# A change to a kernel

A Trainium2 kernel in Tile. Each change is traced through the code before it is run; then its result is given, and at the end why.

## The inputs

From the reference program:

~~~python
kernel_name = 'mk_xattn_ffn_d2_seqx_r4_5add20'
~~~

The reference program's inputs, by name, type and shape:

~~~text
x: float32 [4, 512, 256]
ctx_1024: float32 [4, 512, 256]
L0_xattn_W_diff: float32 [256, 256]
L0_xattn_b_diff: float32 [256]
L0_xattn_ln_g: float32 [256]
L0_xattn_ln_b: float32 [256]
L0_xattn_W1: float32 [1024, 256]
L0_xattn_b1: float32 [1024]
L0_xattn_W2: float32 [256, 1024]
L0_xattn_b2: float32 [256]
L0_ffn_W_in: float32 [256, 256]
L0_ffn_b_in: float32 [256]
L0_ffn_W_gate: float32 [256, 8]
L0_ffn_b_gate: float32 [8]
L0_ffn_W1: float32 [8, 256, 1024]
L0_ffn_b1: float32 [8, 1024]
L0_ffn_W2: float32 [8, 1024, 256]
L0_ffn_b2: float32 [8, 256]
L0_ffn_W_out: float32 [256, 256]
L0_ffn_b_out: float32 [256]
L1_xattn_Wq: float32 [256, 256]
L1_xattn_bq: float32 [256]
L1_xattn_Wk: float32 [256, 256]
L1_xattn_bk: float32 [256]
L1_xattn_Wv: float32 [256, 256]
L1_xattn_bv: float32 [256]
L1_xattn_Wo: float32 [256, 256]
L1_xattn_bo: float32 [256]
L1_ffn_w_red: float32 [256, 16]
L1_ffn_wg: float32 [8, 16]
L1_ffn_W1: float32 [8, 256, 512]
L1_ffn_b1: float32 [8, 512]
L1_ffn_W2: float32 [8, 512, 256]
L1_ffn_b2: float32 [8, 256]
~~~

## The kernel

This version passes the check below. Parts that the changes do not touch are left out, as marked.

~~~python
from contextlib import ExitStack
from itertools import chain
import numpy as np
import concourse.bacc as bacc
import concourse.bass as bass
import concourse.tile as tile
from concourse import mybir
from concourse._compat import with_exitstack
from concourse.bass import ts
from concourse.bass_utils import run_bass_kernel_spmd
from concourse.masks import make_identity
F32 = mybir.dt.float32
AF = mybir.ActivationFunctionType
ALU = mybir.AluOpType
AX = mybir.AxisListType
I32 = mybir.dt.int32
B, S, D = 4, 512, 256
P = 128
NT = S // P
NC = D // P
HD = 1024
NE = 8
H1 = 512
HEADS, DH = 16, 16
NG = 4
RED = 16
LN_EPS = 1e-5
P_EPS = 1e-8
N = B * S
CAP = N
ROW = D + 1
TT = 256
TILES0 = (2 * N + NE * (TT - 1)) // TT
TILES1 = (N + NE * (TT - 1)) // TT
NOWHERE = 1 << 20
@with_exitstack
def xattn_ffn_kernel(ctx: ExitStack, tc: tile.TileContext, a: dict, out: bass.AP):
    nc = tc.nc
    const = ctx.enter_context(tc.tile_pool(name="const", bufs=1))
    wpool = ctx.enter_context(tc.tile_pool(name="weights", bufs=2))
    small = ctx.enter_context(tc.tile_pool(name="small", bufs=3))
    xtp = ctx.enter_context(tc.tile_pool(name="xnT", bufs=2))
    psT = ctx.enter_context(tc.tile_pool(name="psT", bufs=2, space=bass.MemoryType.PSUM))
    fp0 = ctx.enter_context(tc.tile_pool(name="f0", bufs=1))
    layer0 = ExitStack()
    cpool = layer0.enter_context(tc.tile_pool(name="context", bufs=1))
    xs, cs = [], []
    def load_batch(b):
        xb = const.tile([P, NT, D], F32, tag=f"x{b}", name=f"x{b}")
        cb = cpool.tile([P, NT, D + 2], F32, tag=f"c{b}", name=f"c{b}")
        nc.sync.dma_start(xb, a["x"][b].rearrange("(p t) d -> p t d", t=NT))
        nc.sync.dma_start(cb[:, :, 0:D], a["ctx_1024"][b].rearrange("(p t) d -> p t d", t=NT))
        nc.gpsimd.memset(cb[:, :, D : D + 2], 1.0)
        xs.append(xb)
        cs.append(cb)
    load_batch(0)
    ident = const.tile([P, P], F32, tag="ident", name="ident")
    make_identity(nc, ident)
    halved = const.tile([P, NT], F32, tag="halved", name="halved")
    nc.gpsimd.memset(halved, -0.5)
    def rows(name, n=D):
        w = const.tile([P, NC, n], F32, tag=name, name=name)
        nc.sync.dma_start(w, a[name].rearrange("(c p) n -> p c n", p=P))
        return w
    def columns(name):
        w = const.tile(list(a[name].shape), F32, tag=name, name=name)
        nc.sync.dma_start(w, a[name])
        return w
    def spread_row(name, n=D):
        w = const.tile([P, n], F32, tag=name, name=name)
        nc.sync.dma_start(w, a[name].partition_broadcast(P))
        return w
    def packed(name):
        padded = wpool.tile([P, NC, HEADS, 32], F32, tag="w1", name=f"{name}_in")
        w = const.tile([P, NC, HEADS, DH], F32, tag=name, name=name)
        nc.sync.dma_start(padded, a[name].rearrange("(c p) (h r) -> p c h r", p=P, r=32))
        def pack():
            for c in range(NC):
                nc.gpsimd.tensor_copy(w[:, c, :, :], padded[:, c, :, 1 : 1 + DH])
        return w.rearrange("p c h d -> p c (h d)"), pack
    def packed_column(name):
        w = const.tile([P, NC], F32, tag=name, name=name)
        for hd in range(HEADS):
            c, r = divmod(hd * DH, P)
            g, j = divmod(hd, 4)
            nc.sync.dma_start(w[r : r + DH, c : c + 1], a[name][32 * j + 1 : 32 * j + 1 + DH, g : g + 1])
        return w
    def load_w1(ap, n):
        w = wpool.tile([P, NC, n], F32, tag="w1", name="w1")
        nc.sync.dma_start(w, ap.rearrange("(c p) n -> p c n", p=P))
        return w
    def load_w2(ap, n):
        w = wpool.tile([P, n // P, D], F32, tag="w2", name="w2")
        nc.sync.dma_start(w, ap.rearrange("(k p) n -> p k n", p=P))
        return w
    (wk, pack_wk), wv = packed("Wk_pad"), rows("L1_xattn_Wv")
    bk, bv = packed_column("bk_pad"), spread_row("L1_xattn_bv")
    load_batch(1)
# ... lines 99 to 104 left out
    w_in = const.tile([P, NC, D + NE], F32, tag="w_in", name="w_in")
# ... lines 106 to 110 left out
    def load_later():
        w_out, b_out = rows("L0_ffn_W_out"), spread_row("L0_ffn_b_out")
        (wq, pack), bo = packed("Wq_pad"), spread_row("L1_xattn_bo")
        pack()
        bq = packed_column("bq_pad")
        wo = const.tile([P, NC, D], F32, tag="wo", name="wo")
        for hd in range(HEADS):
            c, r = divmod(hd * DH, P)
            nc.sync.dma_start(wo[r : r + DH, c, :], a["Wo_pad"][32 * hd + 1 : 32 * hd + 1 + DH, :])
        w_red, wg = rows("L1_ffn_w_red", RED), columns("L1_ffn_wg")
        return w_out, b_out, wq, bo, bq, wo, w_red, wg
    before = const.tile([P, P], F32, tag="before", name="before")
    ones = const.tile([P, P], F32, tag="ones", name="ones")
    region = const.tile([P, NT, NE], F32, tag="region", name="region")
    full = const.tile([P, NE, CAP // TT], F32, tag="full", name="full")
    number = const.tile([P, TILES0, NE], F32, tag="number", name="number")
    falling = const.tile([P, NT, NE], F32, tag="falling", name="falling")
    nowhere = const.tile([P, ROW], F32, tag="nowhere", name="nowhere")
    def constants():
        nc.gpsimd.memset(nowhere[:, 0:D], 0.0)
        nc.gpsimd.iota(
            nowhere[:, D:ROW].bitcast(I32), pattern=[[0, 1]], base=NOWHERE, channel_multiplier=0
        )
        nc.gpsimd.memset(before, 1.0)
        nc.gpsimd.affine_select(
            before, before, pattern=[[1, P]], compare_op=ALU.is_gt, fill=0.0, base=0, channel_multiplier=-1
        )
        nc.gpsimd.memset(ones, 1.0)
        for e in range(NE):
            nc.gpsimd.memset(falling[:, :, e : e + 1], float(NE - e))
            nc.gpsimd.memset(region[:, :, e : e + 1], float(e * CAP))
        for j in range(CAP // TT):
            nc.gpsimd.memset(full[:, :, j : j + 1], float(j * TT))
        for i in range(TILES0):
            nc.gpsimd.memset(number[:, i, :], float(i))
    sent = [tc.dram_tile([(NE + 1) * CAP, ROW], F32, name=f"sent{layer}") for layer in range(2)]
    came = [tc.dram_tile([picks * N, D], F32, name=f"came{layer}") for layer, picks in enumerate((2, 1))]
    PIECES = 16
    def clear(layer):
        n = (NE + 1) * CAP // PIECES
        for i in range(PIECES):
            piece = nc.sync.dma_start(
                sent[layer][i * n : (i + 1) * n, :].rearrange("(p r) w -> p r w", p=P),
                nowhere.unsqueeze(1).to_broadcast([P, n // P, ROW]),
            )
            tc.keep_in_program_order(piece)
            yield
    keys = [tc.dram_tile([D, S], F32, name=f"keys{b}") for b in range(B)]
    values = [tc.dram_tile([P, NT * D], F32, name=f"values{b}") for b in range(B)]
    def pad(n):
        for _ in range(n):
            yield
    def over(v, n):
        return v.unsqueeze(2).to_broadcast([P, v.shape[1], n])
    def per_token(v, n=NT):
        return v.unsqueeze(1).to_broadcast([P, n, v.shape[1]])
    def normalize(dst, src, engine=None):
        n = src.shape[1]
        stats = small.tile([P, n, nc.vector.BN_STATS_DIM], F32, tag="stats", name="stats")
        mv = small.tile([P, n, nc.vector.BN_AGGR_DIM], F32, tag="mv", name="mv")
        var = small.tile([P, n], F32, tag="var", name="var")
        rstd = small.tile([P, n], F32, tag="rstd", name="rstd")
        for t in range(n):
            nc.vector.bn_stats(stats[:, t, :], src[:, t, 0:D])
            nc.vector.bn_aggr(mv[:, t, :], stats[:, t, :])
        nc.vector.tensor_scalar(var, mv[:, :, 1], LN_EPS, None, ALU.add)
        nc.gpsimd.tensor_tensor(rstd, var, halved[:, 0:n], ALU.pow)
        for t in range(n):
            (engine or nc.vector).tensor_scalar(
                dst[:, t, 0:D], src[:, t, 0:D], mv[:, t, 0:1], rstd[:, t : t + 1], ALU.subtract, ALU.mult
            )
    def transposed(dst, src, finish=None):
        for c in range(NC):
            ps = psT.tile([P, S], F32, tag="psT", name="psTr")
            for t in range(NT):
                nc.tensor.transpose(ps[:, ts(t, P)], src[:, t, ts(c, P)], ident)
            if finish is not None:
                finish(dst[:, c, :], ps, c)
            elif c % 2:
                nc.scalar.copy(dst[:, c, :], ps)
            else:
                nc.vector.tensor_copy(dst[:, c, :], ps)
    def first_max(lg, ones, k):
        n = lg.shape[1]
        m = small.tile([P, n], F32, tag=f"fm_m{k}", name=f"fm_m{k}")
        key = small.tile([P, n, NE], F32, tag=f"fm_k{k}", name=f"fm_k{k}")
        top = small.tile([P, n], F32, tag=f"fm_t{k}", name=f"fm_t{k}")
        nc.vector.tensor_reduce(m, lg, AX.X, ALU.max)
        nc.vector.tensor_tensor(key, lg, over(m, NE), ALU.is_equal)
        nc.vector.tensor_tensor(key, key, falling[:, 0:n, :], ALU.mult)
        nc.vector.tensor_reduce(top, key, AX.X, ALU.max)
        nc.vector.tensor_tensor(ones[:, :, k, :], key, over(top, NE), ALU.is_equal)
        return m
    class Dispatch:
        def __init__(self, layer, pool):
            self.layer, self.pool, self.group = layer, pool, f"send{layer}"
            self.seen = pool.tile([P, NT + 1, NE], F32, tag="seen0", name="seen0")
            nc.vector.memset(self.seen[:, 0, :], 0.0)
        def rows_of(self, b, picks, pool):
            self.rows = []
            for k in range(picks):
                r = pool.tile([P, NT, ROW], F32, tag=f"rows{k}", name=f"rows{k}", bufs=1)
                nc.gpsimd.iota(
                    r[:, :, D:ROW].bitcast(I32), pattern=[[1, NT], [0, 1]], base=k * N + b * S, channel_multiplier=NT
                )
                self.rows.append(r)
            return self.rows
        def send(self, b, tts, chosen, psum, tag):
            pool, seen = self.pool, self.seen
# ... lines 220 to 222 left out
            if picks == 2:
                both = small.tile([P, n, NE], F32, tag="both", name="both")
# ... lines 225 to 227 left out
            rank = psum.tile([P, n, NE], F32, tag=tag, name="rank")
            nc.tensor.matmul(rank, before, both, start=True, stop=False)
            nc.tensor.matmul(rank, ones, seen[:, these, :], start=False, stop=True)
            place = small.tile([P, n, NE], F32, tag="place", name="place")
            mine = small.tile([P, n, picks, NE], F32, tag="mine", name="mine")
            at = small.tile([P, n, picks], F32, tag="at", name="at")
            slot = pool.tile([P, n, picks], I32, tag="slot", name="slot", bufs=2)
# ... lines 235 to 240 left out
            for t in tts:
                for k, r in enumerate(self.rows):
                    i = nc.gpsimd.indirect_dma_start(
                        out=sent[self.layer][:, :],
                        out_offset=bass.IndirectOffsetOnAxis(ap=slot[:, t - tts[0], k : k + 1], axis=0),
                        in_=r[:, t, :],
                        in_offset=None,
                    )
                    tc.declare_no_dep(i.ins, group=self.group, reason="rows of their own")
                    tc.add_to_no_dep_group(self.group, i.ins)
            if tts[-1] == NT - 1:
                nxt = pool.tile([P, NT + 1, NE], F32, tag=f"seen{(b + 1) % 2}", name=f"seen{b + 1}")
                nc.vector.tensor_copy(nxt[:, 0, :], seen[:, NT, :])
                self.seen = nxt
        def plan(self, psum, tag):
            pool = self.pool
            pn = psum.tile([P, NE], F32, tag=tag, name="pn")
            nc.tensor.matmul(pn, ones, self.seen[:, 0, :], start=True, stop=True)
            n = small.tile([P, NE], F32, tag="n", name="n")
            nc.vector.tensor_copy(n, pn)
            more = small.tile([P, NE, CAP // TT], F32, tag="more", name="more")
            nc.vector.tensor_tensor(more, over(n, CAP // TT), full, ALU.is_gt)
            count = small.tile([P, NE], F32, tag="count", name="count")
            nc.vector.tensor_reduce(count, more, AX.X, ALU.add)
            end = small.tile([P, NE], F32, tag="end", name="end")
            nc.vector.tensor_tensor_scan(end, ones[:, 0:NE], count, 0.0, ALU.mult, ALU.add)
            past = small.tile([P, TILES0, NE], F32, tag="past", name="past")
            e = small.tile([P, TILES0], F32, tag="e_of", name="e_of")
            first = small.tile([P, TILES0], F32, tag="first", name="first")
# ... lines 270 to 275 left out
            nc.vector.tensor_tensor(first, number[:, :, 0], first, ALU.subtract)
            nc.vector.tensor_scalar(first, first, float(TT), None, ALU.mult)
            nc.vector.scalar_tensor_tensor(first, e, float(CAP), first, ALU.mult, ALU.add)
            nc.vector.tensor_scalar(first, first, float(NE * CAP), None, ALU.min)
            nc.vector.tensor_scalar(e, e, float(NE - 1), None, ALU.min)
            total = pool.tile([P, 1], I32, tag="total_i", name="total_i")
            nc.vector.tensor_copy(total, end[:, NE - 1 : NE])
            self.total = nc.values_load(total[0:1, 0:1], min_val=0, max_val=TILES0)
            self.row = pool.tile([P, TILES0], I32, tag="row_i", name="row_i")
            self.expert = pool.tile([P, TILES0], I32, tag="expert_i", name="expert_i")
            nc.vector.tensor_copy(self.row, first)
            nc.vector.tensor_copy(self.expert, e)
        def tiles(self, n_tiles, usual, n, w1_all, w2_all, b1_all, b2_all, func, tp, midp, pm_pool, po_pool, also):
            def load(i):
                e = nc.sync.value_load(self.expert[0:1, i : i + 1], min_val=0, max_val=NE - 1)
                row = nc.sync.value_load(self.row[0:1, i : i + 1], min_val=0, max_val=NE * CAP)
                rows = tp.tile([P, TT // P, ROW], F32, tag="rows", name="rows")
                nc.sync.dma_start(rows, sent[self.layer][bass.ds(row, TT), :].rearrange("(s p) w -> p s w", p=P))
                w1 = load_w1(w1_all[bass.ds(e, 1)].rearrange("o d n -> (o d) n"), n)
                w2 = load_w2(w2_all[bass.ds(e, 1)].rearrange("o k d -> (o k) d"), n)
                b1 = tp.tile([P, n // P], F32, tag="b1", name="b1")
                nc.sync.dma_start(b1, b1_all[:, bass.ds(e * (n // P), n // P)])
                b2 = tp.tile([P, D], F32, tag="b2", name="b2")
                nc.sync.dma_start(b2, b2_all[bass.ds(e, 1), :].to_broadcast([P, D]))
                return rows, w1, w2, b1, b2
            def turn(rows):
                ps = psT.tile([P, NC, TT // P, P], F32, tag="psT", name="psIn")
                for u in range(TT // P):
                    for c in range(NC):
                        nc.tensor.transpose(ps[:, c, u, :], rows[:, u, ts(c, P)], ident)
                inT = tp.tile([P, NC, TT], F32, tag="inT", name="inT")
                nc.vector.tensor_copy(inT, ps.rearrange("p c u n -> p c (u n)"))
                return inT
            def give(rows, w2, b2, mid):
                y = tp.tile([P, TT // P, D], F32, tag="y", name="y")
                def take(u, po):
                    nc.vector.tensor_tensor(y[:, u, :], po, b2, ALU.add)
                    i = nc.gpsimd.indirect_dma_start(
                        out=came[self.layer][:, :],
                        out_offset=bass.IndirectOffsetOnAxis(ap=rows[:, u, D:ROW].bitcast(I32), axis=0),
                        in_=y[:, u, :],
                        in_offset=None,
                        bounds_check=came[self.layer].shape[0] - 1,
                        oob_is_err=False,
                    )
                    tc.declare_no_dep(i.ins, group=f"take{self.layer}", reason="rows of their own")
                    tc.add_to_no_dep_group(f"take{self.layer}", i.ins)
                project(mid, w2, po_pool, take)
            def run(first, last):
                rows, w1, w2, b1, b2 = load(first)
                inT = turn(rows)
                for i in range(first, last):
                    mid = hidden(w1, n, inT, b1, func, midp, pm_pool)
                    now = rows, w2, b2, mid
                    if i + 1 < last:
                        rows, w1, w2, b1, b2 = load(i + 1)
                        inT = turn(rows)
                    give(*now)
                    next(also, None)
            run(0, usual)
            with tc.If(self.total > usual):
                run(usual, n_tiles)
    def hidden(w1, n, inT, bias, func, midp, psum):
        m = inT.shape[2]
        mid = midp.tile([P, n // P, m], F32, tag="mid", name="mid")
        for k in range(n // P):
            pm = psum.tile([P, m], F32, tag="pm", name="pm")
            for c in range(NC):
                nc.tensor.matmul(pm, w1[:, c, ts(k, P)], inT[:, c, :], start=c == 0, stop=c == NC - 1)
            if func == AF.Relu and k % 2:
                nc.vector.tensor_scalar(mid[:, k, :], pm, bias[:, k : k + 1], 0.0, ALU.add, ALU.max)
            else:
                nc.scalar.activation(mid[:, k, :], pm, func, bias=bias[:, k : k + 1])
        return mid
    def project(mid, w2, psum, use):
        n = mid.shape[1]
        for t in range(mid.shape[2] // P):
            po = psum.tile([P, D], F32, tag="po", name="po")
            for k in range(n):
                nc.tensor.matmul(po, mid[:, k, ts(t, P)], w2[:, k, :], start=k == 0, stop=k == n - 1)
            use(t, po)
    def probabilities(p, log, src):
        s = small.tile([P, NT], F32, tag="pr_s", name="pr_s")
        r = small.tile([P, NT], F32, tag="pr_r", name="pr_r")
        nc.scalar.activation(p, src, AF.Tanh)
        yield
        nc.vector.tensor_scalar(p, p, 0.499, 0.5, ALU.mult, ALU.add)
        nc.vector.tensor_reduce(s, p, AX.X, ALU.add)
        nc.vector.tensor_scalar(s, s, P_EPS, None, ALU.add)
        nc.vector.reciprocal(r, s)
        for t in range(NT):
            nc.vector.tensor_scalar(p[:, t, :], p[:, t, :], r[:, t : t + 1], P_EPS, ALU.mult, ALU.max)
        yield
        nc.scalar.activation(log, p, AF.Ln)
        yield
    def negated(dst, ps, c):
        if c % 2:
            nc.scalar.mul(dst, ps, -1.0)
        else:
            nc.vector.tensor_scalar(dst, ps, -1.0, None, ALU.mult)
    def affine(dst, ps, c):
        nc.vector.tensor_scalar(dst, ps, ln_g_col[:, c : c + 1], ln_b_col[:, c : c + 1], ALU.mult, ALU.add)
    with tc.tile_pool(name="l0a", bufs=2) as lp, tc.tile_pool(name="l0tmp", bufs=2) as tp, tc.tile_pool(
        name="l0mid", bufs=1
    ) as midp, tc.tile_pool(
        name="l0p_m", bufs=3, space=bass.MemoryType.PSUM
    ) as pm_pool, tc.tile_pool(name="l0p_o", bufs=3, space=bass.MemoryType.PSUM) as po_pool:
        qs, ps_, logs, fs = {}, {}, {}, {}
        def front(b):
            xb, cb = xs[b], cs[b]
            q = qs[b] = lp.tile([P, NT, D], F32, tag="q", name=f"q{b}")
            qp = ps_[b] = tp.tile([P, NT, D], F32, tag="qp", name="qp")
            ql = logs[b] = tp.tile([P, NT, D], F32, tag="ql", name="ql")
            kp = tp.tile([P, NT, D], F32, tag="kp", name="kp", bufs=1)
            kl = tp.tile([P, NT, D], F32, tag="kl", name="kl", bufs=1)
            normalize(q, xb)
            yield
            of_q, of_k = probabilities(qp, ql, q), probabilities(kp, kl, cb[:, :, 0:D])
            for _ in of_k:
                next(of_q)
                yield
            nc.vector.tensor_tensor(qp, qp, kp, ALU.subtract)
            nc.gpsimd.tensor_tensor(q, q, per_token(b_diff), ALU.add)
            yield
            nc.vector.tensor_tensor(ql, ql, kl, ALU.subtract)
            yield
        def attend(b):
            cb, q = cs[b], qs[b]
            dT = xtp.tile([P, NC, S], F32, tag="xnT", name="dT")
            lT = lp.tile([P, NC, S], F32, tag="lT", name="lT")
            transposed(dT, ps_[b])
            yield
            transposed(lT, logs[b])
            yield
            es = lp.tile([P, NT, S], F32, tag="es", name="es", bufs=1)
            for m in range(NT):
                pm = pm_pool.tile([P, S], F32, tag="pm", name="pm_sid")
                for c in range(NC):
                    nc.tensor.matmul(pm, lT[:, c, ts(m, P)], dT[:, c, :], start=c == 0, stop=c == NC - 1)
                nc.scalar.activation(es[:, m, :], pm, AF.Exp, scale=-1.0 / D**0.5)
                yield
            neg = tp.tile([P, NT, D], F32, tag="neg", name="neg", bufs=1)
            for t in range(NT):
                pf = po_pool.tile([P, D + 2], F32, tag="po", name="pf")
                for m in range(NT):
                    nc.tensor.matmul(pf, es[:, m, ts(t, P)], cb[:, m, :], start=m == 0, stop=m == NT - 1)
                rs = small.tile([P, 1], F32, tag="rs", name="rs")
                nc.vector.reciprocal(rs, pf[:, D : D + 1])
                nc.vector.scalar_tensor_tensor(
                    neg[:, t, :], pf[:, 0:D], rs, cb[:, t, 0:D], ALU.mult, ALU.subtract
                )
                yield
            diffT = lp.tile([P, NC, S], F32, tag="lT", name="diffT")
            transposed(diffT, neg, negated)
            yield
            f = fs[b] = lp.tile([P, NT, D], F32, tag="f", name="f")
            for t in range(NT):
                pd = po_pool.tile([P, D], F32, tag="po", name="pd")
                for c in range(NC):
                    nc.tensor.matmul(pd, diffT[:, c, ts(t, P)], wdT[:, c, :], start=c == 0, stop=c == NC - 1)
                nc.vector.tensor_tensor(f[:, t, :], pd, q[:, t, :], ALU.add)
                yield
        def perceive(b):
            xb, f = xs[b], fs[b]
            h = tp.tile([P, NT, D], F32, tag="h", name="h", bufs=1)
# ... lines 441 to 444 left out
            hT = xtp.tile([P, NC, S], F32, tag="xnT", name="hT")
            transposed(hT, h, affine)
            yield
            mid = midp.tile([P, HD // P, S], F32, tag="mid", name="mid")
            for k in range(HD // P):
                pm = pm_pool.tile([P, S], F32, tag="pm", name="pm")
                for c in range(NC):
                    nc.tensor.matmul(pm, w1_mlp[:, c, ts(k, P)], hT[:, c, :], start=c == 0, stop=c == NC - 1)
                nc.scalar.activation(mid[:, k, :], pm, AF.Gelu, bias=b1_mlp[:, k : k + 1])
                yield
            for t in range(NT):
                po = po_pool.tile([P, D], F32, tag="po", name="po")
                for k in range(HD // P):
                    nc.tensor.matmul(
                        po, mid[:, k, ts(t, P)], w2_mlp[:, k, :], start=k == 0, stop=k == HD // P - 1
                    )
                    if k % 4 == 3:
# ... lines 462 to 469 left out
        def gate_weights():
            ps = psT.tile([P, NC, D], F32, tag="psT", name="psW")
            for m in range(NC):
                for c in range(NC):
                    nc.tensor.transpose(ps[:, m, ts(c, P)], w_in[:, c, ts(m, P)], ident)
            turned = xtp.tile([P, NC, D], F32, tag="xnT", name="turned")
            nc.scalar.copy(turned, ps)
            b_all = xtp.tile([P, NC, P], F32, tag="xnT", name="b_all")
            nc.vector.tensor_copy(b_all, b_in.unsqueeze(2).to_broadcast([P, NC, P]))
            yield
            pg = psT.tile([P, NC, NE], F32, tag="psT", name="pw")
            for c in range(NC):
                for m in range(NC):
                    nc.tensor.matmul(
                        pg[:, c, :], turned[:, m, ts(c, P)], w_gate[:, m, :], start=m == 0, stop=m == NC - 1
                    )
            nc.vector.tensor_copy(w_in[:, :, D : D + NE], pg)
            pb = psT.tile([P, D + NE], F32, tag="psT", name="pb")
            for c in range(NC):
                nc.tensor.matmul(pb[:, ts(c, P)], b_all[:, c, :], ident, start=True, stop=True)
            for c in range(NC):
                nc.tensor.matmul(pb[:, D : D + NE], b_all[:, c, :], w_gate[:, c, :], start=c == 0, stop=c == NC - 1)
# ... lines 492 to 494 left out
        def select_weights():
            sq = small.tile([NE, RED], F32, tag="wg_sq", name="wg_sq")
            nrm = small.tile([NE, 1], F32, tag="wg_n", name="wg_n")
            nc.vector.tensor_tensor(sq, wg, wg, ALU.mult)
            nc.vector.tensor_reduce(nrm, sq, AX.X, ALU.add)
            nc.vector.tensor_scalar(nrm, nrm, 1e-8, None, ALU.max)
            nc.gpsimd.tensor_tensor(nrm, nrm, halved[0:NE, 0:1], ALU.pow)
            nc.vector.tensor_scalar(sq, wg, nrm, None, ALU.mult)
            yield
            pw = psT.tile([P, S], F32, tag="psT", name="pw")
            nc.tensor.transpose(pw[0:RED, D : D + NE], sq, ident[0:NE, 0:NE])
            for c in range(NC):
                nc.tensor.transpose(pw[0:RED, ts(c, P)], w_red[:, c, :], ident)
            turned = xtp.tile([P, NC, S], F32, tag="xnT", name="turned")
            nc.vector.tensor_copy(turned[0:RED, 0, 0 : D + NE], pw[0:RED, 0 : D + NE])
            yield
            pg = psT.tile([P, NC, NE], F32, tag="psT", name="pw")
            for c in range(NC):
                nc.tensor.matmul(
                    pg[:, c, :], turned[0:RED, 0, ts(c, P)], turned[0:RED, 0, D : D + NE], start=True, stop=True
                )
            nc.vector.tensor_copy(w_sel, pg)
            yield
        def choose(b, half):
            while (b, half) not in made:
                yield
            xb, two = xs[b], range(2 * half, 2 * half + 2)
            these = slice(2 * half, 2 * half + 2)
            if half == 0:
                send.rows_of(b, 2, tp)
            to = list(send.rows)
            xn = tp.tile([P, 2, D], F32, tag="xn", name="xn", bufs=1)
            normalize(xn, xb[:, these, :])
            yield
            ps = psT.tile([P, NC, 2, P], F32, tag="psT", name="psGate")
            for c in range(NC):
                for u in range(2):
                    nc.tensor.transpose(ps[:, c, u, :], xn[:, u, ts(c, P)], ident)
            xnT = tp.tile([P, NC, 2 * P], F32, tag="gT", name="gT", bufs=1)
            nc.scalar.copy(xnT, ps.rearrange("p c u n -> p c (u n)"))
            yield
            lg = small.tile([P, 2, NE], F32, tag="lg", name="lg")
            pts = []
            for u, t in enumerate(two):
                pt = po_pool.tile([P, D + NE], F32, tag="po", name="pt")
                for c in range(NC):
                    nc.tensor.matmul(pt, xnT[:, c, ts(u, P)], w_in[:, c, :], start=c == 0, stop=c == NC - 1)
                nc.vector.tensor_tensor(lg[:, u, :], pt[:, D : D + NE], b_row[:, D : D + NE], ALU.add)
                nc.vector.tensor_tensor(to[0][:, t, 0:D], pt[:, 0:D], b_row[:, 0:D], ALU.add)
            nc.scalar.copy(to[1][:, these, 0:D], to[0][:, these, 0:D])
            yield
            chosen = small.tile([P, 2, 2, NE], F32, tag="chosen", name="chosen")
            m1 = first_max(lg, chosen, 0)
            rest = small.tile([P, 2, NE], F32, tag="rest", name="rest")
            nc.vector.scalar_tensor_tensor(rest, chosen[:, :, 0, :], -1e30, lg, ALU.mult, ALU.add)
            m2 = first_max(rest, chosen, 1)
            yield
            send.send(b, two, chosen, po_pool, "po")
            nc.gpsimd.tensor_tensor(xb[:, these, :], xb[:, these, :], per_token(b_out, 2), ALU.add)
            yield
            if half == 0:
                shares.append(fp0.tile([P, 2, NT], F32, tag=f"share{b}", name=f"share{b}"))
            share = shares[b][:, :, these]
            nc.vector.tensor_tensor(share[:, 1, :], m2, m1, ALU.subtract)
            nc.scalar.activation(share[:, 1, :], share[:, 1, :], AF.Exp)
            nc.vector.tensor_scalar(share[:, 0, :], share[:, 1, :], 1.0, None, ALU.add)
            nc.vector.reciprocal(share[:, 0, :], share[:, 0, :])
            nc.vector.tensor_tensor(share[:, 1, :], share[:, 1, :], share[:, 0, :], ALU.mult)
            yield
        def remember(b):
            cb = cs[b]
            kc = wpool.tile([P, 2, NC, S], F32, tag="w1", name="kc")
            vc = wpool.tile([P, NT, D], F32, tag="w2", name="vc")
            cT, kc = kc[:, 0, :, :], kc[:, 1, :, :]
            for c in range(NC):
                ps = pm_pool.tile([P, S], F32, tag="pm", name="psTr1")
                for t in range(NT):
                    nc.tensor.transpose(ps[:, ts(t, P)], cb[:, t, ts(c, P)], ident)
                nc.scalar.copy(cT[:, c, :], ps)
                yield
            for m in range(NC):
                ps = pm_pool.tile([P, S], F32, tag="pm", name="pk")
                for c in range(NC):
                    nc.tensor.matmul(ps, wk[:, c, ts(m, P)], cT[:, c, :], start=c == 0, stop=c == NC - 1)
                nc.scalar.activation(kc[:, m, :], ps, AF.Identity, bias=bk[:, m : m + 1])
                yield
            nc.sync.dma_start(keys[b].rearrange("(m p) s -> p m s", p=P), kc)
            for t in range(0, NT, 2):
                pv = po_pool.tile([P, 2, D], F32, tag="po", name="pv")
                for u in range(2):
                    for c in range(NC):
                        nc.tensor.matmul(
                            pv[:, u, :], cT[:, c, ts(t + u, P)], wv[:, c, :], start=c == 0, stop=c == NC - 1
                        )
                    yield
                nc.vector.tensor_tensor(
                    vc[:, t : t + 2, :], pv, bv.unsqueeze(1).to_broadcast([P, 2, D]), ALU.add
                )
                yield
            nc.sync.dma_start(values[b], vc.rearrange("p t d -> p (t d)"))
        def part(steps, n):
            for _ in range(n):
                if next(steps, "end") == "end":
                    return
                yield
        def together(*steps):
            while steps:
                steps = [x for x in steps if next(x, "end") != "end"]
        made, shares = set(), []
        send = Dispatch(0, fp0)
        w_sel = fp0.tile([P, NC, NE], F32, tag="w_sel", name="w_sel")
        b_row = fp0.tile([P, D + NE], F32, tag="b_row", name="b_row")
        clear0 = clear(0)
        fronts, attends, mlps, memory = ([g(b) for b in range(B)] for g in (front, attend, perceive, remember))
        gates = [chain(choose(b, 0), choose(b, 1)) for b in range(B)]
        SCORES, HIDDEN = 2 + NT, 1 + HD // P
        next(fronts[0])
        pack_wk()
        together(fronts[0], part(memory[0], 2))
        constants()
        together(part(attends[0], SCORES), memory[0], fronts[1])
        together(attends[0], memory[1])
        next(mlps[0])
        w_out, b_out, wq, bo, bq, wo, w_red, wg = load_later()
        together(part(attends[1], SCORES), gate_weights(), part(clear0, 4))
        together(select_weights())
        for b in range(B):
            near = lambda steps, n=1: steps[b + n : b + n + 1]
            together(
                part(mlps[b], HIDDEN), *near(attends), *near(fronts, 2),
                *(part(g, 6) for g in near(gates, -1)), part(clear0, 6),
            )
            for g in near(mlps):
                next(g)
            together(
                mlps[b], *(part(g, SCORES) for g in near(attends, 2)), *near(gates, -1), part(clear0, 6),
                *(memory[2:3] if b == 2 else ()), *((gates[3], chain(pad(8), memory[3])) if b == 3 else ()),
            )
    layer0.close()
    heads = ctx.enter_context(tc.tile_pool(name="heads", bufs=1))
    kTs, vas, qTs = [], [], []
    def places(pool):
        i = len(kTs)
        kT = pool.tile([P, NG, S], F32, tag=f"kT{i}", name=f"kT{i}")
        qT = pool.tile([P, NG, S], F32, tag=f"qT{i}", name=f"qT{i}")
        va = pool.tile([P, NT, HEADS, 32], F32, tag=f"va{i}", name=f"va{i}")
        kTs.append(kT)
        qTs.append(qT)
        vas.append(va)
        for w in (kT, qT, va):
            tc.keep_in_program_order(nc.gpsimd.memset(w, 0.0))
            yield
        tc.keep_in_program_order(nc.gpsimd.memset(va[:, :, :, 0:1], 1.0))
        for r in range(4):
            tc.keep_in_program_order(nc.gpsimd.memset(kT[32 * r : 32 * r + 1, :, :], 1.0))
            yield
    def fetch(b):
        kT, va = kTs[b % 2], vas[b % 2]
        for hd in range(HEADS):
            g, r = divmod(hd, 4)
            tc.keep_in_program_order(
                nc.sync.dma_start(kT[32 * r + 1 : 32 * r + 1 + DH, g, :], keys[b][hd * DH : (hd + 1) * DH, :])
            )
            if r == 3:
                yield
        vc = heads.tile([P, NT, HEADS, DH], F32, tag="vc", name="vc1")
        tc.keep_in_program_order(nc.sync.dma_start(vc.rearrange("p t h d -> p (t h d)"), values[b]))
        yield
        for t in range(NT):
            tc.keep_in_program_order(nc.gpsimd.tensor_copy(va[:, t, :, 1 : 1 + DH], vc[:, t, :, :]))
            yield
    with tc.tile_pool(name="f0tmp", bufs=2) as tp, tc.tile_pool(
        name="f0mid", bufs=2
    ) as midp, tc.tile_pool(
        name="f0p_m", bufs=3, space=bass.MemoryType.PSUM
    ) as pm_pool, tc.tile_pool(name="f0p_o", bufs=3, space=bass.MemoryType.PSUM) as po_pool:
# ... lines 671 to 677 left out
        for b in range(B):
            y1 = tp.tile([P, NT, D], F32, tag="xn", name="y1")
            y2 = tp.tile([P, NT, D], F32, tag="tT", name="y2")
            nc.sync.dma_start(y1, back[0, b])
            nc.sync.dma_start(y2, back[1, b])
            for t in range(NT):
                nc.vector.tensor_scalar(y1[:, t, :], y1[:, t, :], shares[b][:, 0, t : t + 1], None, ALU.mult)
                nc.vector.scalar_tensor_tensor(
                    y1[:, t, :], y2[:, t, :], shares[b][:, 1, t : t + 1], y1[:, t, :], ALU.mult, ALU.add
                )
            aT = xtp.tile([P, NC, S], F32, tag="xnT", name="aT")
            transposed(aT, y1)
            def add_x(t, po, xb=xs[b]):
                nc.vector.tensor_tensor(xb[:, t, :], po, xb[:, t, :], ALU.add)
            project(aT, w_out, po_pool, add_x)
    after = ExitStack()
    fp = after.enter_context(tc.tile_pool(name="f1", bufs=1))
    shares1 = []
    with tc.tile_pool(name="l1a", bufs=2) as lp, tc.tile_pool(name="l1s", bufs=1) as sp, tc.tile_pool(
        name="l1p_s", bufs=6, space=bass.MemoryType.PSUM
    ) as ps_pool:
        AHEAD = 2
# ... lines 700 to 703 left out
        def flipped(dst, src, name):
            for c in range(NC):
                ps = psT.tile([P, S], F32, tag="psT", name=name)
                for t in range(NT):
                    nc.tensor.transpose(ps[:, ts(t, P)], src[:, t, ts(c, P)], ident)
                nc.scalar.copy(dst[:, c, :], ps)
                yield
        def prepare(b):
            xb = xs[b]
            xn = sp.tile([P, NT, D], F32, tag="xn", name="xn1")
            xnT = xtp.tile([P, NC, S], F32, tag="xnT", name="xnT1")
            qc = qcs[b] = sp.tile([P, NC, S], F32, tag="qc", name="qc")
# ... lines 716 to 719 left out
            for m in range(NC):
                ps = psT.tile([P, S], F32, tag="psT", name="pq")
                for c in range(NC):
                    nc.tensor.matmul(ps, wq[:, c, ts(m, P)], xnT[:, c, :], start=c == 0, stop=c == NC - 1)
                nc.scalar.activation(qc[:, m, :], ps, AF.Identity, bias=bq[:, m : m + 1])
                yield
        def place(b):
# ... lines 727 to 729 left out
            if b > 1:
                for r in range(4):
                    nc.gpsimd.memset(qT[32 * r : 32 * r + 1, :, :], 0.0)
            for hd in range(HEADS):
                g, r = divmod(hd, 4)
                m, at = divmod(hd * DH, P)
                tc.keep_in_program_order(
                    nc.sync.dma_start(qT[32 * r + 1 : 32 * r + 1 + DH, g, :], qcs[b][at : at + DH, m, :])
                )
        def scores(kind, i, t, head):
            b, g = divmod(i, NG)
            r = slice(32 * head, 32 * head + 32)
            sc = ps_pool.tile([P, S], F32, tag="sc", name="scT" if kind else "sc")
            of, by = (kTs, qTs) if kind else (qTs, kTs)
            return sc, (of[b % 2][r, g, ts(t, P)], by[b % 2][r, g, :])
        def quartet(i, n):
            by_query, by_key = i + AHEAD < groups, i >= 0
            t, pair = divmod(n, 2)
            if by_query and by_key:
                what = [(0, 2 * pair), (1, 2 - 2 * pair), (0, 2 * pair + 1), (1, 3 - 2 * pair)]
            elif pair:
                return
            else:
                what = [(int(by_key), head) for head in range(4)]
# ... lines 754 to 756 left out
            for kind, head, sc, _ in made:
                if kind:
                    ex = exs[t, head] = lp.tile([P, S], F32, tag="ex", name="ex", bufs=10)
# ... lines 760 to 763 left out
        def put_greatest(i):
            b, g = divmod(i, NG)
            pt = psT.tile([P, S], F32, tag="psT", name="pt")
            for t in range(NT):
                nc.tensor.transpose(pt[:, ts(t, P)], nms[i % 2][:, t, :, :].rearrange("p j r -> p (j r)"), ident)
            nc.vector.tensor_tensor(qTs[b % 2][:, g, :], pt, qTs[b % 2][:, g, :], ALU.add)
        def weigh(i, t, av):
            b, g = divmod(i, NG)
            for head in range(4):
                nc.tensor.matmul(
                    av[32 * head : 32 * head + 32, :],
                    vas[b % 2][:, t, 4 * g + head, :],
                    exs.pop((t, head)),
                    start=t == 0,
                    stop=t == NT - 1,
                )
        def divide(i, avs):
            b, g = divmod(i, NG)
            if g == 0:
                ctxs[b] = lp.tile([P, NT, HEADS, DH], F32, tag="ctx", name="ctx")
            ps = psT.tile([P, NT, 4, 32], F32, tag="psT", name="psCtx")
            for t in range(NT):
                nc.tensor.transpose(ps[:, t, :, :].rearrange("p j r -> p (j r)"), avs[:, ts(t, P)], ident)
            rs = small.tile([P, NT, 4], F32, tag="rs1", name="rs1")
            nc.vector.reciprocal(rs, ps[:, :, :, 0])
# ... lines 789 to 794 left out
        def finish(b):
            xb = xs[b]
            cxT = xtp.tile([P, NC, S], F32, tag="xnT", name="cxT")
            yield from flipped(cxT, ctxs[b].rearrange("p t h d -> p t (h d)"), "psTr2")
            for t in range(0, NT, 2):
                po = psT.tile([P, 2, D], F32, tag="psT", name="po1")
                for u in range(2):
                    for c in range(NC):
                        nc.tensor.matmul(
                            po[:, u, :], cxT[:, c, ts(t + u, P)], wo[:, c, :], start=c == 0, stop=c == NC - 1
                        )
                nc.vector.tensor_tensor(xb[:, t : t + 2, :], po, xb[:, t : t + 2, :], ALU.add)
                yield
        def choose(b):
            (to,) = send.rows_of(b, 1, fp)
            xnT = xtp.tile([P, NC, S], F32, tag="xnT", name="xnT2")
            normalize(to, xs[b], nc.gpsimd if b < B - 1 else nc.vector)
            yield from pad(2)
            yield from flipped(xnT, to, "psTr3")
            pg = psT.tile([P, NT, NE], F32, tag="psT", name="pg1")
            for t in range(NT):
                for c in range(NC):
                    nc.tensor.matmul(
                        pg[:, t, :], xnT[:, c, ts(t, P)], w_sel[:, c, :], start=c == 0, stop=c == NC - 1
                    )
            lg = small.tile([P, NT, NE], F32, tag="lg", name="lg1")
            nc.vector.tensor_copy(lg, pg)
            chosen = small.tile([P, NT, 1, NE], F32, tag="chosen", name="chosen1")
            m1 = first_max(lg, chosen, 0)
            yield from pad(2)
            send.send(b, range(NT), chosen, psT, "psT")
            score = fp.tile([P, NT], F32, tag=f"score{b}", name=f"score{b}")
            z = small.tile([P, NT, NE], F32, tag="z", name="z")
            nc.vector.tensor_tensor(z, lg, over(m1, NE), ALU.subtract)
            nc.scalar.activation(z, z, AF.Exp)
            nc.vector.tensor_reduce(score, z, AX.X, ALU.add)
            nc.vector.reciprocal(score, score)
            shares1.append(score)
            yield
        nms = []
        for i in range(2):
            nms.append(sp.tile([P, NT, 4, 32], F32, tag=f"nm{i}", name="nm"))
# ... lines 837 to 839 left out
        def step():
            while side and next(side[0], "end") == "end":
                side.pop(0)
        with tc.manual_schedule(engines={mybir.EngineType.PE}):
# ... lines 844 to 849 left out
            for i in range(-AHEAD, groups + 1):
                if (i + AHEAD) % NG == 0 and (i + AHEAD) // NG + 1 < B:
                    side.append(prepare((i + AHEAD) // NG + 1))
                for n in range(2 * NT):
# ... lines 854 to 856 left out
                    if n == 0 and i > 0:
                        weigh(i - 1, NT - 1, av)
                        avs = lp.tile([P, S], F32, tag="avs", name="avs")
                        nc.scalar.copy(avs, av)
                    elif n % 2 == 0 and n and 0 <= i < groups:
                        if t == 0:
                            av = psT.tile([P, S], F32, tag="psT", name="av")
# ... lines 864 to 878 left out
    with tc.tile_pool(name="f1tmp", bufs=2) as tp, tc.tile_pool(
        name="f1mid", bufs=2
    ) as midp, tc.tile_pool(
        name="f1p_m", bufs=3, space=bass.MemoryType.PSUM
    ) as pm_pool, tc.tile_pool(name="f1p_o", bufs=3, space=bass.MemoryType.PSUM) as po_pool:
# ... lines 884 to 889 left out
        for b in range(B):
            y1 = tp.tile([P, NT, D], F32, tag="y1", name="y1")
# ... lines 892 to 898 left out
_AS_THEY_ARE = [
# ... lines 900 to 905 left out
def _columns(v):
    return v.reshape(-1, P).T
def _head_columns(w, first=0.0):
    padded = np.zeros((w.shape[0], HEADS, 32), np.float32)
    padded[:, :, 0] = first
    padded[:, :, 1 : 1 + DH] = w.reshape(-1, HEADS, DH)
    return padded.reshape(w.shape[0], HEADS * 32)
def kernel(**inputs):
# ... lines 914 to 931 left out
    for name, v in laid.items():
        v = np.ascontiguousarray(v)
        arrays[f"in_{name}"] = v
        aps[name] = nc.dram_tensor(f"in_{name}", v.shape, mybir.dt.from_np(v.dtype), kind="ExternalInput").ap()
    out = nc.dram_tensor("out_x", (B, S, D), F32, kind="ExternalOutput").ap()
# ... lines 937 to 941 left out
~~~

## The check

Each version is built for the chip and then run in the instruction-level simulator with its race detector on. The run must end, and the outputs must be finite and agree with the reference within bounds. A version can fail by a data race, a semaphore race, a deadlock, NaN or inf, wrong values, a read of memory that it has not written, or a refusal by the build. The simulator fills memory that was never written with NaN and refuses most reads of bytes that still belong to an earlier tile. Tile gives a tile its slot at its first write; tiles of one tag take their slots in the order in which the code first writes them, while other ready work may be reordered; a deadlock over slots is found when the kernel is built.

## Change 1, to the kernel above

~~~diff
--- before.py
+++ after.py
@@ -71,7 +71,7 @@
         nc.sync.dma_start(w, a[name].partition_broadcast(P))
         return w
     def packed(name):
-        padded = wpool.tile([P, NC, HEADS, 32], F32, tag="w1", name=f"{name}_in")
+        padded = wpool.tile([P, NC, HEADS, 32], F32, tag="w2", name=f"{name}_in")
         w = const.tile([P, NC, HEADS, DH], F32, tag=name, name=name)
         nc.sync.dma_start(padded, a[name].rearrange("(c p) (h r) -> p c h r", p=P, r=32))
         def pack():
@@ -180,16 +180,18 @@
                 dst[:, t, 0:D], src[:, t, 0:D], mv[:, t, 0:1], rstd[:, t : t + 1], ALU.subtract, ALU.mult
             )
     def transposed(dst, src, finish=None):
+        turns = []
         for c in range(NC):
             ps = psT.tile([P, S], F32, tag="psT", name="psTr")
             for t in range(NT):
-                nc.tensor.transpose(ps[:, ts(t, P)], src[:, t, ts(c, P)], ident)
+                turns.append(nc.tensor.transpose(ps[:, ts(t, P)], src[:, t, ts(c, P)], ident))
             if finish is not None:
                 finish(dst[:, c, :], ps, c)
             elif c % 2:
                 nc.scalar.copy(dst[:, c, :], ps)
             else:
                 nc.vector.tensor_copy(dst[:, c, :], ps)
+        return turns
     def first_max(lg, ones, k):
         n = lg.shape[1]
         m = small.tile([P, n], F32, tag=f"fm_m{k}", name=f"fm_m{k}")
@@ -357,8 +359,7 @@
     def probabilities(p, log, src):
         s = small.tile([P, NT], F32, tag="pr_s", name="pr_s")
         r = small.tile([P, NT], F32, tag="pr_r", name="pr_r")
-        nc.scalar.activation(p, src, AF.Tanh)
-        yield
+        yield nc.scalar.activation(p, src, AF.Tanh)
         nc.vector.tensor_scalar(p, p, 0.499, 0.5, ALU.mult, ALU.add)
         nc.vector.tensor_reduce(s, p, AX.X, ALU.add)
         nc.vector.tensor_scalar(s, s, P_EPS, None, ALU.add)
@@ -381,6 +382,10 @@
         name="l0p_m", bufs=3, space=bass.MemoryType.PSUM
     ) as pm_pool, tc.tile_pool(name="l0p_o", bufs=3, space=bass.MemoryType.PSUM) as po_pool:
         qs, ps_, logs, fs = {}, {}, {}, {}
+        def in_order(b, *instructions):
+            for i in instructions:
+                if b == 0 and i is not None:
+                    tc.keep_in_program_order(i)
         def front(b):
             xb, cb = xs[b], cs[b]
             q = qs[b] = lp.tile([P, NT, D], F32, tag="q", name=f"q{b}")
@@ -391,8 +396,8 @@
             normalize(q, xb)
             yield
             of_q, of_k = probabilities(qp, ql, q), probabilities(kp, kl, cb[:, :, 0:D])
-            for _ in of_k:
-                next(of_q)
+            for of in of_k, of_q, of_k, of_q, of_k, of_q:
+                in_order(b, next(of))
                 yield
             nc.vector.tensor_tensor(qp, qp, kp, ALU.subtract)
             nc.gpsimd.tensor_tensor(q, q, per_token(b_diff), ALU.add)
@@ -403,7 +408,7 @@
             cb, q = cs[b], qs[b]
             dT = xtp.tile([P, NC, S], F32, tag="xnT", name="dT")
             lT = lp.tile([P, NC, S], F32, tag="lT", name="lT")
-            transposed(dT, ps_[b])
+            in_order(b, *transposed(dT, ps_[b]))
             yield
             transposed(lT, logs[b])
             yield
@@ -569,13 +574,14 @@
             for c in range(NC):
                 ps = pm_pool.tile([P, S], F32, tag="pm", name="psTr1")
                 for t in range(NT):
-                    nc.tensor.transpose(ps[:, ts(t, P)], cb[:, t, ts(c, P)], ident)
-                nc.scalar.copy(cT[:, c, :], ps)
+                    in_order(b, nc.tensor.transpose(ps[:, ts(t, P)], cb[:, t, ts(c, P)], ident))
+                in_order(b, nc.scalar.copy(cT[:, c, :], ps))
                 yield
             for m in range(NC):
                 ps = pm_pool.tile([P, S], F32, tag="pm", name="pk")
                 for c in range(NC):
-                    nc.tensor.matmul(ps, wk[:, c, ts(m, P)], cT[:, c, :], start=c == 0, stop=c == NC - 1)
+                    k = nc.tensor.matmul(ps, wk[:, c, ts(m, P)], cT[:, c, :], start=c == 0, stop=c == NC - 1)
+                    in_order(b, k)
                 nc.scalar.activation(kc[:, m, :], ps, AF.Identity, bias=bk[:, m : m + 1])
                 yield
             nc.sync.dma_start(keys[b].rearrange("(m p) s -> p m s", p=P), kc)
@@ -583,9 +589,10 @@
                 pv = po_pool.tile([P, 2, D], F32, tag="po", name="pv")
                 for u in range(2):
                     for c in range(NC):
-                        nc.tensor.matmul(
+                        v = nc.tensor.matmul(
                             pv[:, u, :], cT[:, c, ts(t + u, P)], wv[:, c, :], start=c == 0, stop=c == NC - 1
                         )
+                        in_order(b, v)
                     yield
                 nc.vector.tensor_tensor(
                     vc[:, t : t + 2, :], pv, bv.unsqueeze(1).to_broadcast([P, 2, D]), ALU.add
@@ -609,10 +616,12 @@
         gates = [chain(choose(b, 0), choose(b, 1)) for b in range(B)]
         SCORES, HIDDEN = 2 + NT, 1 + HD // P
         next(fronts[0])
+        next(fronts[0])
         pack_wk()
-        together(fronts[0], part(memory[0], 2))
+        together(part(memory[0], 2))
+        together(fronts[0], memory[0])
         constants()
-        together(part(attends[0], SCORES), memory[0], fronts[1])
+        together(part(attends[0], SCORES), fronts[1], part(memory[1], 2))
         together(attends[0], memory[1])
         next(mlps[0])
         w_out, b_out, wq, bo, bq, wo, w_red, wg = load_later()
~~~

### Trace

1. Hunks in order.
 - `packed`: `padded` moves from tag `w1` to tag `w2` in `wpool` (bufs=2).
 - `transposed`: collects the transposes in `turns` and returns them.
 - `probabilities`: its first yield hands out the Tanh instruction.
 - `in_order`: new; it calls `tc.keep_in_program_order` for b == 0 only.
 - `front`: six separate `next` calls, each followed by a yield, instead of three paired ones.
 - `attend`: pins the dT transposes (PE, tag psT).
 - `remember`: pins the transposes, cT copies (ACT), key matmuls and value matmuls (tags pm, po, w1).
 - Driver: two `next(fronts[0])`, then two steps of memory[0], then fronts[0] with the rest of memory[0], then `constants()`; memory[1] gets two steps earlier.

2. Size of the moved tile. `[P, NC, HEADS, 32]` is 2·16·32·4 = 4096 B per partition. Tag w2 also holds `[P, n // P, D]`: 4096 B at n=512, 8192 B at n=1024, and `vc` at 4·256·4 = 4096 B. Tag w1 keeps `kc` at 2·2·512·4 = 8192 B. Neither tag's maximum rises because of the move.

3. Slots of w2. Does `w2_mlp`, which lives through mlps[3], leave the others stuck? Its load line falls in an omitted region before load_later or near it; its use is `w2_mlp[:, k, :]` to the end of `perceive`. Taking it as one permanent holder, one slot is left. The sequence there is Wk_in, vc0, vc1, Wq_in, vc2, vc3. Wk_in's last reader is `pack_wk()`, traced before memory[0] writes vc0 by `nc.vector.tensor_tensor(vc[:, t : t + 2, :]...`. vc0's last reader is the `values[0]` store, traced when memory[0] runs out, before memory[1] begins. vc1's store is traced inside `together(attends[0], memory[1])`, before `load_later()` writes Wq_in. Its `pack()` follows in the same function, and vc2 comes only at `memory[2:3] if b == 2`. Each release precedes the next first write in the code.

4. Slots of w1. With one slot for `w1_mlp`, the other sees kc0, kc1, kc2, kc3. kc1's first write is now in `part(memory[1], 2)`, which is earlier than before. Is kc0 still open then? Its readers are the key matmuls, the `keys[0]` store and the value matmuls on cT, all in memory[0]. `together(fronts[0], memory[0])` has exhausted memory[0], trailing store included. kc0 can be released.

5. Step counts of `probabilities`. First `next`: Tanh, yields the instruction. Second: scaling, sum, reciprocal and the four normalizing ops, yields None. Third: Ln, yields None. Nothing follows the third yield. The tuple `of_k, of_q, of_k, of_q, of_k, of_q` gives each generator exactly three, so kp, kl, qp and ql are all complete before `nc.vector.tensor_tensor(qp, qp, kp, ALU.subtract)`. `in_order` skips None. Front's own yields stay bare, so `together`'s comparison with "end" never sees an instruction.

6. Step counts of the driver. front(0) yields 1 + 6 + 2 = 9 times; two are consumed first and the rest in `together`. Middle fronts run under `together` without `part`, so their longer count loses no work; front(3) is likewise run out in the b=1 round. `part(memory[0], 2)` covers c=0 and c=1: eight transposes and both halves of cT. The key and value steps follow. attends[0] takes six steps: dT, lT and four score tiles, matching SCORES = 2 + 4. dT and lT need ps_[0] and logs[0], complete because fronts[0] ended.

7. Values read earlier than before. memory[0] now finishes before `constants()`. It reads `ident`, `wk` (packed by the preceding `pack_wk()`), `wv`, `bk`, `bv` and cs[0], all written above. It reads nothing that `constants()` fills. memory[1] reads cs[1], filled by `load_batch(1)`. `halved`, used by normalize, is set near the top. No unwritten read appears.

8. Single-buffer tiles kp and kl. front(1) starts in the `together` after the one that exhausted front(0), so kp(0)'s reader and kl(0)'s reader are traced first. The tags pr_s and pr_r have three slots, and the alternation k then q is as before. qp(2) starts after attends[0] is finished, so dT's transposes have released qp(0).

9. PSUM pools: psT 2, pm 3, po 3. psTr1, pk, pm_sid and psTr are each filled and evacuated within one step. `pv` stays open across two yields, while `pf` or `pd` takes and frees one other po slot per step: two of three. Eight banks in all, unchanged. pv's matmul groups for u=0 and u=1 still open and close in sequence; the pinning tightens b=0 only.

10. Pins. Could the new PE and ACT order close a cycle with slots? ACT pins in code order: Tanh(k), two cT copies, Tanh(q). PE pins: memory[0] transposes, key matmuls, value matmuls, then dT transposes. The dT ones are pinned after their evacuations are traced, but the pins on PE are still requested in trace order. Test for a cycle: take the earliest unexecuted instruction. Its data sources and pinned predecessors are earlier, hence done. Its tile's slot can be held only by earlier tiles of that tag, and steps 3, 4, 8 and 9 find enough of those already finished at that point. No cycle closes.

11. Engine legality and ordering. No operand of any engine changes; tags, returned handles, pins and trace order do. Data dependences on Wk_in, vc, kc and the DRAM `keys` and `values` remain tracked by tile accesses, and no `declare_no_dep` is added. Name capture: `k` and `v` in `remember` are local and shadow nothing used there.

12. Omitted lines (where w1_mlp and w2_mlp load, part of gate_weights, perceive and send) are not altered by the diff. The riskiest new access is the Wk_in DMA and its pack sharing w2 with vc0; it is closed by `pack_wk()` standing before the first step of memory[0]. Next is the early kc1 write, closed by `together(fronts[0], memory[0])`. The forecast is a clean run with unchanged values.

Verdict before the run: it passes the check (chance of passing: 88 in 100).

### Result

The version deadlocked.

~~~text
DeadlockException: Deadlock detected!
Tile rows0_1474 (needed by I-1475, InstIota from kernel.py::215) is waiting for a slot of tag 'rows0' (without tag= or offset=, a tile's tag is its name) of pool 'l0tmp' (bufs=1); all of that tag's slots are held by rows0_1031.
Tile rows1_1476 (needed by I-1477, InstIota from kernel.py::215) is waiting for a slot of tag 'rows1' (without tag= or offset=, a tile's tag is its name) of pool 'l0tmp' (bufs=1); all of that tag's slots are held by rows1_1033.
Tile kp_1011 (needed by I-1063, InstActivation from kernel.py::362) is waiting for a slot of tag 'kp' (without tag= or offset=, a tile's tag is its name) of pool 'l0tmp' (bufs=1); all of that tag's slots are held by kp_708.
If the tiles on a line above must be live at the same time, raise bufs= for their tag or give some of them another tag.
  line 946, in kernel: with tile.TileContext(nc) as tc:
~~~

## Trying a fix

kp_708 belongs to front(2), kp_1011 to front(3); rows0_1031 and rows1_1033 to choose(0), 1474 and 1476 to choose(1). All readers of each holder are traced before its successor's first write, so these are symptoms. I-1063 and the iotas I-1475 and I-1477 wait on slots alone. Front(2) stalls if attend(0) stalls: qp(2) needs qp(0), which the dT transposes read. Likely cause: `in_order(b, *transposed(dT, ps_[b]))` pins eight transposes only after `transposed` has traced all eight and both evacuations. Every other pin follows its instruction at once; a late pin can order an early transpose behind later work that needs it. Each transpose must be pinned when created, before anything else is traced. A callback does that and keeps the PE order wanted.

~~~diff
--- before.py
+++ after.py
@@ -180,10 +180,11 @@
                 dst[:, t, 0:D], src[:, t, 0:D], mv[:, t, 0:1], rstd[:, t : t + 1], ALU.subtract, ALU.mult
             )
-    def transposed(dst, src, finish=None):
-        turns = []
+    def transposed(dst, src, finish=None, keep=None):
         for c in range(NC):
             ps = psT.tile([P, S], F32, tag="psT", name="psTr")
             for t in range(NT):
-                turns.append(nc.tensor.transpose(ps[:, ts(t, P)], src[:, t, ts(c, P)], ident))
+                turn = nc.tensor.transpose(ps[:, ts(t, P)], src[:, t, ts(c, P)], ident)
+                if keep is not None:
+                    keep(turn)
             if finish is not None:
                 finish(dst[:, c, :], ps, c)
@@ -192,5 +193,4 @@
             else:
                 nc.vector.tensor_copy(dst[:, c, :], ps)
-        return turns
     def first_max(lg, ones, k):
         n = lg.shape[1]
@@ -409,5 +409,5 @@
             dT = xtp.tile([P, NC, S], F32, tag="xnT", name="dT")
             lT = lp.tile([P, NC, S], F32, tag="lT", name="lT")
-            in_order(b, *transposed(dT, ps_[b]))
+            transposed(dT, ps_[b], keep=lambda i: in_order(b, i))
             yield
             transposed(lT, logs[b])
~~~

With each dT transpose pinned as it is traced, the pin can point only at earlier work, so attend(0) can drain, qp(0) is released and front(2) frees kp_708. No tile, byte count or value changes. The risk is that the late pin is not the fault: the message names no instruction of attend(0), and another pin on PE or ACT could hold the same chain. The diagnosis is inferred, which limits the confidence. Chance of passing: 57 in 100.

The patched version passed the check.

The pass confirms that the late pins on the `dT` transposes brought the deadlock: the patch moves only those calls, and the same eight transposes stay pinned for batch 0. It does not show which edge a late call adds, and the patched version was not run on a chip. The fault is cured for the check, with no part of the change given up. No other late pin stands in the printed lines.

## Why change 1 failed

The moment of the call decides, not only the sequence of the pins. The failing and the patched version make the same eight pins in the same sequence, so the rule comes from comparing the two runs. The body of `keep_in_program_order` is not printed. Before the change no transpose of `transposed` was pinned, and the printed pins in `clear`, `fetch` and `places` each followed their own instruction at once. Raising `bufs=` would not touch the pins (not run).

On a chip. The build stops while the instructions are being ordered, so no program exists and nothing reaches a chip.

The trace in hindsight. Step 10 went wrong. It wrote that the `dT` transposes "are pinned after their evacuations are traced", then "but the pins on PE are still requested in trace order", and concluded "No cycle closes". It assumed that only the relative order of the pins counts and that every pinned predecessor is earlier in trace order. Nothing printed supports that for a late call. The forecast of a clean run in step 12 fell with it, and that step's list of risks named only shared slots and no pin. The printed code did show the odd case: `clear`, `fetch`, `places`, `place` and the new lines in `remember` all pin an instruction before tracing the next one. Only `transposed` returned a list first.

Step 8 tested `kp` only from batch 0 to batch 1 and did not follow its reuse by later batches. No step followed `rows0` or `rows1` between gates, though both have `bufs=1`. The patched version keeps that reuse as it was and passes, so those checks alone would not have found the cause.

To carry over. Where a change adds `tc.keep_in_program_order`, check that each call comes directly after its instruction is traced, before any other instruction. A helper that returns a list to be pinned afterwards can be a different program from one that pins as it goes. The two runs show one late group that deadlocks; they do not show that every late call does, nor whether it matters on which engine the instructions traced in between run.
